# A change to a kernel

A Trainium2 kernel in Tile for eight cores. Each change is traced through the code before it is run; then its result is given, and at the end why.

## The inputs

From the reference program:

~~~python
kernel_name = 'mk_xattn_ffn_d1_seqx_r2_861f9f'
~~~

The reference program's inputs, by name, type and shape, before any split over the cores:

~~~text
x: bfloat16 [2, 2048, 512]
ctx_1024: bfloat16 [2, 77, 512]
L0_xattn_Wq: bfloat16 [512, 512]
L0_xattn_bq: bfloat16 [512]
L0_xattn_Wk: bfloat16 [512, 512]
L0_xattn_bk: bfloat16 [512]
L0_xattn_Wv: bfloat16 [512, 512]
L0_xattn_bv: bfloat16 [512]
L0_xattn_Wo: bfloat16 [512, 512]
L0_xattn_bo: bfloat16 [512]
L0_ffn_w_gate: bfloat16 [1408, 512]
L0_ffn_w_up: bfloat16 [1408, 512]
L0_ffn_w_down: bfloat16 [512, 1408]
~~~

## The kernel

This version passes the check below.

~~~python
import numpy as np
import ml_dtypes
import concourse.bass as bass
from concourse import mybir
from concourse.libnrt import get_dma_mask_from_physical, logical_to_physical_core_id
BF = mybir.dt.bfloat16
F32 = mybir.dt.float32
F16 = mybir.dt.float16
U16 = mybir.dt.uint16
A = mybir.AluOpType
AF = mybir.ActivationFunctionType
X = mybir.AxisListType.X
_ALL = ("core_a", "core_b", "hbm")
GROUP = [list(range(8))]
P = 128
NT = 4
D = 512
S = 77
H = 16
SB = 2.0 ** 14
RND = 1.5 * 2.0 ** 32
EPS = 1e-5
LPOOL = ()
HPOOL = ()
ORDER = """
ta0 ta1 bn0 tac0 bn1 ag0 bn2 sq0 ag1 rc0 bn3 sq1 ct ta2 xl0 ctc ag3 ta3 rc1 ag2 xt0 xl1 sq3 sq2 tac1 rc3 xt1
rc2 xl3 xc0 xl2 xt3 wr0 xc1 xt2 xc3 K xc2 ex wr1 Q3 xb1 ws0 kc ws1 wi0 Q0 xb2 qc3 wi1 wm0 xb3 W wm1 qc0 wc1 wm2
xb0 S3 vc Q2 wR0 mx32 wc0 mx30 Q1 qc2 wQ1 mx31 wm3 S0 qc1 wQ0 wR1 mx33 wQ2 S1 mx03 mx01 wt1 mx13 mx00 mt3 wt0
wtc1 mx10 mx02 mc3 wtc0 mx12 E3 mx11 wQ3 S2 X31 X33 mx23 mt0 mx22 X32 mt1 mx20 X30 wd mx21 mc1 mc0 V30 wdc V31
nr30 E1 nm30 nr31 nm31 mt2 X12 o3 mc2 X13 E2 oc3 X10 O3 X11 X21 X22 E0 X20 lb3 xr3 la3 X23 lv3 V10 lp3 X03 V11
nr10 V20 X02 nm10 V21 ln3 nr11 X00 nr20 nm11 X01 nr21 nm20 o1 xn3 nm21 V00 V01 oc1 nr00 o2 La3 si O1 nm00 Lb3
nr01 Lc3 nm01 oc2 Ld3 o0 Le3 xr1 O2 lb1 oc0 Lf3 la1 lv1 lp1 l3 xr2 lb2 O0 lc3 ln1 la2 lv2 xn1 lp2 G320 La1 xr0
G300 lb0 sg32 Lb1 G311 ln2 la0 Lc1 sg30 lv0 Ld1 xn2 lp0 G301 Le1 Lf1 G331 ln0 gm30 xn0 La2 l1 G321 lc1 La0 G330
Lb2 gm32 Lc2 G121 Lb0 sg33 Ld2 Lc0 G111 Le2 Ld0 G101 gm33 Le0 Ha31 G120 G131 Lf0 sg12 Hb31 Lf2 G100 Hc31 gm12
G110 Hd31 sg10 He31 G130 gm10 sg11 Hf31 l0 sg13 l2 gm11 G310 lc0 gm13 lc2 Ha10 G031 sg31 Ha11 G200 G210 gm31
sg20 Hb11 Hb10 Ha30 G230 sg21 G221 Hc10 sg23 Hb30 Hc11 G020 Hd10 Hd11 G201 He10 sg02 Hc30 G211 He11 Hd30 G001
Hf11 gm21 G021 gm20 He30 G220 Ha20 G000 gm02 sg22 Hf30 G231 sg00 Hb20 gm22 h31 Hc20 gm23 h30 hc31 Hd20 G010
Ha21 hc30 G030 sg01 gm00 D301 He20 sg03 Hb21 Hf10 G011 Hc21 Hf20 h11 gm01 h10 hc11 Hd21 h20 Ha00 D300 hc10 D310
gm03 hc20 Hb00 He21 D10 Hc00 Ha01 Hf21 D20 Hd00 Hb01 yo30 Hc01 h21 He00 Hd01 D11 hc21 Hf00 He01 Hf01 h00 yo1
D21 hc00 h01 yo2 D00 hc01 D01 D311 yo0 yo31
"""
def input_shard_spec():
    rows = (_ALL, None)
    blk = (("core_b", "hbm"), "core_a")
    return {
        "x": ("core_a", ("core_b", "hbm"), None),
        "ctx_1024": ("core_a", None, None),
        "L0_xattn_Wq": blk,
        "L0_xattn_Wk": blk,
        "L0_xattn_Wv": blk,
        "L0_xattn_Wo": blk,
        "L0_ffn_w_gate": rows,
        "L0_ffn_w_up": rows,
        "L0_ffn_w_down": rows,
    }
def kernel(tc, ins, outs):
    nc = tc.nc
    v, act, pe, pool = nc.vector, nc.scalar, nc.tensor, nc.gpsimd
    out = outs[0]
    x = ins["x"]
    cst_np = np.zeros((P, 128 + 4 * S + 32), np.float32)
    cst_np[:, 0:128] = np.eye(P)
    for g in range(4):
        for m in range(4):
            cst_np[32 * g + m, 128 + m * S:128 + (m + 1) * S] = -1.0
        cst_np[32 * g:32 * g + 32, 128 + 4 * S:] = np.eye(32)
    tri = np.where(np.arange(S)[None, :] > np.arange(P)[:, None], -1e30, 0.0)
    mask_np = np.zeros((8, P, 4, S), np.float32)
    for r in (0, 4):
        mask_np[r, :, 0, :] = tri
        for g in range(4):
            for c in range(3):
                mask_np[r, 32 * g:32 * g + 32, 1 + c, :] = tri[32 * c:32 * c + 32]
    cst_d = nc.inline_tensor(cst_np.astype(ml_dtypes.bfloat16), name="cst_c")
    mask_d = nc.inline_tensor(mask_np.reshape(8, P, 4 * S).astype(ml_dtypes.bfloat16), name="mask_c")
    from contextlib import ExitStack
    with ExitStack() as st:
        cp = st.enter_context(tc.sbuf_pool(name="const", bufs=1))
        bank = st.enter_context(tc.psum_pool(name="bank", bufs=8))
        def bankt():
            return bank.tile([P, 512], F32, name="bankt")
        mmt = bankt
        def trt():
            return bankt()[:].bitcast(BF)
        cst = cp.tile([P, 128 + 4 * S + 32], BF, name="cst")
        ident = cst[:, 0:128]
        negsel = cst[:, 128:128 + 4 * S].rearrange("p (m s) -> p m s", m=4)
        id32 = cst[:, 128 + 4 * S:]
        xt = cp.tile([P, NT, D], BF, name="xt")
        wa = cp.tile([P, 4, 256], BF, name="wa")
        ctx = cp.tile([S, D], BF, name="ctx")
        bqk = cp.tile([8, 128], BF, name="bqk")
        bvb = cp.tile([S, D], BF, name="bvb")
        bob = cp.tile([P, D], BF, name="bob")
        mask = cp.tile([P, 4, S], BF, name="mask")
        w = cp.tile([P, 2240], BF, name="w")
        gu = w[:, 0:1536].rearrange("p (g k) -> p g k", g=3)
        eps = cp.tile([P, 1], F32, name="eps")
        scr = cp.tile([P, 1], F32, name="scr")
        v.memset(eps[:], EPS)
        wg, wu, wd = ins["L0_ffn_w_gate"], ins["L0_ffn_w_up"], ins["L0_ffn_w_down"]
        act.dma_start(out=wa[:, 0, :], in_=ins["L0_xattn_Wq"][:, :])
        act.activation(scr[:], eps[:], AF.Sqrt)
        nc.sync.dma_start(out=cst[:], in_=cst_d[:, :])
        nc.sync.dma_start(out=wa[:, 1, :], in_=ins["L0_xattn_Wk"][:, :])
        for t0, t1 in ((0, 1), (1, 2), (2, 4)):
            nc.sync.dma_start(out=xt[:, t0:t1, :], in_=x[0, t0 * P:t1 * P, :].rearrange("(t p) d -> p t d", p=P))
        nc.sync.dma_start(out=ctx[:], in_=ins["ctx_1024"][0])
        for i, b in enumerate(("bq", "bk")):
            nc.sync.dma_start(out=bqk[4 * i:4 * i + 4, :], in_=ins["L0_xattn_" + b][:].rearrange("(m p) -> m p", m=4))
        nc.sync.dma_start(out=wa[:, 2, :], in_=ins["L0_xattn_Wv"][:, :])
        nc.sync.dma_start(out=wa[:, 3, :], in_=ins["L0_xattn_Wo"][:, :])
        pool.memset(w[96:128, 1024:1536], 0.0)
        nc.sync.dma_start(out=gu[:, 0, :], in_=wg[0:128, :])
        nc.sync.dma_start(out=gu[0:48, 1, :], in_=wg[128:176, :])
        nc.sync.dma_start(out=gu[48:128, 1, :], in_=wu[0:80, :])
        nc.sync.dma_start(out=gu[0:96, 2, :], in_=wu[80:176, :])
        pid = nc.sync.partition_id()
        nc.sync.dma_start(out=mask[:].rearrange("p c s -> p (c s)"),
                          in_=mask_d[bass.ds(pid, 1), :, :].rearrange("o p s -> (o p) s"))
        nc.sync.dma_start(out=w[0:64, 1536:2240], in_=wd[:, 0:704])
        nc.sync.dma_start(out=w[64:128, 1536:2240], in_=wd[:, 704:1408])
        nc.sync.dma_start(out=bvb[:], in_=ins["L0_xattn_bv"][:].unsqueeze(0).broadcast_to([S, D]))
        nc.sync.dma_start(out=bob[:], in_=ins["L0_xattn_bo"][:].unsqueeze(0).broadcast_to([P, D]))
        mhalf = cp.tile([P, 1], F32, name="mhalf")
        pool.memset(mhalf[:], -0.5)
        vaug = cp.tile([S, H, 33], BF, name="vaug")
        pool.memset(vaug[:, :, 32:33], 1.0)
        mx = cp.tile([P, NT, 4, 32], BF, name="mx")
        pool.memset(mx[:], 0.0)
        eng = mybir.EngineType
        rot = st.enter_context(tc.sbuf_pool(name="rot", bufs=3))
        st.enter_context(tc.manual_schedule(engines={eng.PE, eng.Activation, eng.DVE, eng.Pool}))
        fns = {}
        T = {}
        def step(name):
            def reg(f):
                fns[name] = f
                return f
            return reg
        def gather(pairs):
            with tc.collective(replica_groups=GROUP, shared_outs=[d[:] for d, _ in pairs], sems=len(pairs)) as cc:
                for (dst, src), recv in zip(pairs, cc.sems):
                    inc = cc.remote_dma_broadcast_einops(dst[:], src[:], remote_sem=recv, repeat="R p n -> S p R n")
                    cc.wait_inc(recv, inc, acquire=[dst[:]])
        def transposes(name, src, n=4):
            T[name] = trt()
            for c in range(n):
                pe.transpose(T[name][:, c * 128:(c + 1) * 128], src[:, c * 128:(c + 1) * 128], ident)
        def four(ap):
            return ap[:, 0:512].rearrange("p (c n) -> p c n", c=4)
        slab_a = [cp.tile([P, 512], BF, name=f"slab_a{j}") for j in range(2)]
        wall_a = [cp.tile([P, 8, 512], BF, name=f"wall_a{j}") for j in range(2)]
        @step("ta")
        def _(i):
            if i % 2 == 0:
                T["ta", i // 2] = trt()
            for c in range(2):
                k = (i % 2 * 2 + c) * 128
                pe.transpose(T["ta", i // 2][:, k:k + 128], wa[:, i, c * 128:(c + 1) * 128], ident)
        @step("tac")
        def _(j):
            act.copy(slab_a[j][:], T["ta", j][:, 0:512])
            T["tac", j] = True
            if ("tac", 1 - j) in T:
                gather(list(zip(wall_a, slab_a)))
        def wslice(i, kc, m=None):
            k = (i % 2 * 2 + kc % 2) * 128
            a = kc // 2 * 4
            wall = wall_a[i // 2]
            if m is None:
                return wall[:, a:a + 4, k:k + 128]
            return wall[:, a + m, k:k + 128]
        xlnT = cp.tile([P, 4, D], BF, name="xlnT")
        st1 = cp.tile([P, NT, 6], F32, name="st1")
        mv1 = cp.tile([P, NT, 2], F32, name="mv1")
        sd1 = cp.tile([P, NT], F32, name="sd1")
        rstd1 = cp.tile([P, NT], F32, name="rstd1")
        xln = cp.tile([P, NT, D], BF, name="xln")
        step("bn")(lambda t: v.bn_stats(st1[:, t, :], xt[:, t, :]))
        step("ag")(lambda t: v.bn_aggr(mv1[:, t, :], st1[:, t, :]))
        step("sq")(lambda t: act.activation(sd1[:, t:t + 1], mv1[:, t, 1:2], AF.Sqrt, bias=eps[:]))
        step("rc")(lambda t: v.reciprocal(rstd1[:, t:t + 1], sd1[:, t:t + 1]))
        step("xl")(lambda t: v.tensor_scalar(xln[:, t, :], xt[:, t, :], mv1[:, t, 0:1], rstd1[:, t:t + 1], op0=A.subtract, op1=A.mult))
        step("xt")(lambda t: transposes(("x", t), xln[:, t]))
        step("xc")(lambda t: act.copy(xlnT[:, :, t * 128:(t + 1) * 128], four(T["x", t])))
        ctxT = cp.tile([P, 4, S], BF, name="ctxT")
        bqkT = cp.tile([P, 8], F32, name="bqkT")
        isq = float(1.0 / np.sqrt(32.0))
        @step("ct")
        def _():
            T["c"] = trt()
            for c in range(4):
                pe.transpose(T["c"][:, c * 128:c * 128 + S], ctx[:, c * 128:(c + 1) * 128], ident[0:S, 0:S])
            pe.transpose(T["c"][:, 512:520], bqk[:], ident[0:8, 0:8])
        @step("ctc")
        def _():
            act.copy(ctxT[:], four(T["c"])[:, :, 0:S])
            act.copy(bqkT[:], T["c"][:, 512:520])
        step("ex")(lambda: act.activation(scr[:], eps[:], AF.Exp))
        step("si")(lambda: act.activation(scr[:], eps[:], AF.Silu))
        kT = cp.tile([P, 4, S], BF, name="kT")
        qT = cp.tile([P, 4, D], BF, name="qT")
        @step("K")
        def _():
            ps = T["K"] = mmt()
            for m in range(4):
                for kc in range(4):
                    pe.matmul(ps[:, m * 128:m * 128 + S], wslice(1, kc, m), ctxT[:, kc, :], start=(kc == 0), stop=(kc == 3))
        step("kc")(lambda: v.tensor_tensor(kT[:], T["K"][:].rearrange("p (m s) -> p m s", m=4)[:, :, 0:S],
                                           bqkT[:, 4:8].unsqueeze(2).broadcast_to([P, 4, S]), A.add))
        @step("Q")
        def _(t):
            ps = T["Q", t] = mmt()
            for m in range(4):
                for kc in range(4):
                    pe.matmul(ps[:, m * 128:(m + 1) * 128], wslice(0, kc, m), xlnT[:, kc, t * 128:(t + 1) * 128], start=(kc == 0), stop=(kc == 3))
        @step("qc")
        def _(t):
            for m in range(4):
                act.activation(qT[:, m, t * 128:(t + 1) * 128], T["Q", t][:, m * 128:(m + 1) * 128], AF.Identity, bias=bqkT[:, m:m + 1])
        @step("W")
        def _():
            ps = T["W"] = mmt()
            for kc in range(4):
                pe.matmul(ps[0:S, :], ctxT[:, kc, :], wslice(2, kc), start=(kc == 0), stop=(kc == 3))
        step("vc")(lambda: v.tensor_tensor(vaug[:, :, 0:32], T["W"][0:S, :].rearrange("p (h d) -> p h d", h=H),
                                           bvb[:].rearrange("p (h d) -> p h d", h=H), A.add))
        nb = 140
        wam = cp.tile([P, nb], F32, name="wam")
        wsc = cp.tile([P, nb], BF, name="wsc")
        wsf = cp.tile([P, nb], F32, name="wsf")
        winv = cp.tile([P, nb], F32, name="winv")
        wy = cp.tile([P, 2240], F16, name="wy")
        wq = w
        part = (slice(0, 96), slice(96, 140))
        pcol = (slice(0, 1536), slice(1536, 2240))
        grp = ((0, 32), (32, 32), (64, 32), (96, 44))
        step("wr")(lambda j: v.tensor_reduce(wam[:, part[j]], w[:, pcol[j]].rearrange("p (b j) -> p b j", j=16), axis=X, op=A.max,
                                             apply_absolute_value=True))
        step("ws")(lambda j: v.tensor_scalar(wsf[:, part[j]], wam[:, part[j]], SB / 6.0, 1e-12 * SB, op0=A.mult, op1=A.max))
        step("wc")(lambda j: v.tensor_copy(wsc[:, part[j]], wsf[:, part[j]]))
        step("wi")(lambda j: v.reciprocal(winv[:, part[j]], wsf[:, part[j]]))
        step("wR")(lambda j: v.tensor_scalar(wy[:, pcol[j]].bitcast(U16), wy[:, pcol[j]].bitcast(U16), RND, -RND, op0=A.add, op1=A.add))
        @step("wm")
        def _(g):
            g0, n = grp[g]
            e = slice(g0 * 16, (g0 + n) * 16)
            v.tensor_tensor(wy[:, e].rearrange("p (j b) -> p b j", j=16), w[:, e].rearrange("p (b j) -> p b j", j=16),
                            winv[:, g0:g0 + n].unsqueeze(2).broadcast_to([P, n, 16]), A.mult)
        @step("wQ")
        def _(g):
            g0, n = grp[g]
            e = slice(g0 * 16, (g0 + n) * 16)
            v.tensor_tensor(wq[:, e].rearrange("p (j b) -> p j b", j=16), wy[:, e].rearrange("p (j b) -> p j b", j=16),
                            wsc[:, g0:g0 + n].unsqueeze(1).broadcast_to([P, 16, n]), A.mult)
        slab_g = cp.tile([P, 1408], BF, name="slab_g")
        wall_g = cp.tile([P, 8, 1408], BF, name="wall_g")
        slab_d = cp.tile([P, 704], BF, name="slab_d")
        wall_d = cp.tile([P, 8, 704], BF, name="wall_d")
        @step("wt")
        def _(cpair):
            ps = T["wt", cpair] = trt()
            for ci in range(2):
                c = cpair * 2 + ci
                for g in range(3):
                    n = 128 if g < 2 else 96
                    pe.transpose(ps[:, ci * 352 + g * 128: ci * 352 + g * 128 + n],
                                 wq[0:n, g * 512 + c * 128: g * 512 + (c + 1) * 128], ident[0:n, 0:n])
        @step("wtc")
        def _(cpair):
            act.copy(slab_g[:, cpair * 704:(cpair + 1) * 704], T["wt", cpair][:, 0:704])
            T["wtc", cpair] = True
            if ("wtc", 1 - cpair) in T:
                gather([(wall_g, slab_g)])
        @step("wd")
        def _():
            wdq = wq[:, 1536:2240]
            ps, pt = trt(), trt()
            T["wd"] = ps, pt
            for c in range(5):
                pe.transpose(ps[:, c * 64:(c + 1) * 64], wdq[0:64, c * 128:(c + 1) * 128], ident[0:64, 0:64])
            pe.transpose(ps[0:64, 320:384], wdq[0:64, 640:704], ident[0:64, 0:64])
            pe.transpose(pt[64:128, 0:64], wdq[64:128, 0:64], ident[64:128, 64:128])
            for c in range(5):
                pe.transpose(pt[:, (1 + c) * 64:(2 + c) * 64], wdq[64:128, 64 + c * 128:64 + (c + 1) * 128], ident[64:128, 64:128])
        @step("wdc")
        def _():
            ps, pt = T["wd"]
            act.copy(slab_d[:, 0:320], ps[:, 0:320])
            act.copy(slab_d[0:64, 320:384], ps[0:64, 320:384])
            act.copy(slab_d[64:128, 320:384], pt[64:128, 0:64])
            act.copy(slab_d[:, 384:704], pt[:, 64:384])
            gather([(wall_d, slab_d)])
        mT = cp.tile([P, D], BF, name="mT")
        pT = [cp.tile([S, 4, 4, 128], BF, name=f"pT{t}") for t in range(NT)]
        rbuf = cp.tile([P, NT, 8, D], BF, name="rbuf")
        x2b = cp.tile([P, NT, D], BF, name="x2b")
        xqT = cp.tile([P, NT, 4, 128], BF, name="xqT")
        tok = [slice(t * 128, (t + 1) * 128) for t in range(NT)]
        rg = [slice(32 * g, 32 * g + 32) for g in range(4)]
        def sb(shape, dt, name, t):
            small = int(np.prod(shape[1:])) < 200
            T[name, t] = cp.tile(shape, dt, name=f"{name}_{t}") if small else rot.tile(shape, dt, name=name)
            return T[name, t]
        @step("S")
        def _(t):
            ps = [bankt() for _ in range(4)]
            for g in range(4):
                T["S", t, g] = ps[g]
            if t == 0:
                for g in range(4):
                    pe.matmul(ps[g][:, 0:4 * S], ident, mask[:, 0].unsqueeze(1).broadcast_to([P, 4, S]), start=True, stop=False)
            for m in range(4):
                for g in range(4):
                    pe.matmul(ps[g][:, m * S:(m + 1) * S], qT[rg[g], m, tok[t]], kT[rg[g], m, :], start=(t > 0), stop=(t > 0 or m == 3))
        step("mx")(lambda t, g: v.tensor_reduce(mx[:, t, g, 0:4], T["S", t, g][:, 0:4 * S].rearrange("p (m s) -> p m s", m=4),
                                                axis=X, op=A.max))
        step("mt")(lambda t: transposes(("m", t), mx[:, t].rearrange("p g c -> p (g c)"), 1))
        step("mc")(lambda t: act.copy(mT[:, tok[t]], T["m", t][:, 0:128]))
        @step("E")
        def _(t):
            ps = [bankt() for _ in range(4)]
            for g in range(4):
                T["E", t, g] = ps[g]
            for m in range(4):
                c0 = m * 128
                for g in range(4):
                    pe.matmul(ps[g][0:S, c0:c0 + 128], kT[rg[g], m, :], qT[rg[g], m, tok[t]], start=True, stop=False)
                for g in range(4):
                    pe.matmul(ps[g][0:S, c0:c0 + 128], negsel[rg[g], m, :], mT[rg[g], tok[t]], start=False, stop=(t > 0))
                if t == 0:
                    for c in range(3):
                        for g in range(4):
                            pe.matmul(ps[g][0:S, c0 + 32 * c:c0 + 32 * c + 32], mask[rg[g], 1 + c, :], id32[rg[g], :],
                                      start=False, stop=(c == 2))
        step("X")(lambda t, g: act.activation(pT[t][:, g], T["E", t, g][0:S, :].rearrange("p (m n) -> p m n", m=4), AF.Exp, scale=isq))
        @step("V")
        def _(t, i):
            if i == 0:
                sb([P, D], BF, "ao", t)
                sb([P, H], F32, "rs", t)
            ps = T["V", t, i] = bankt()
            for k in range(8):
                h = 8 * i + k
                pe.matmul(ps[:, k * 33:k * 33 + 33], pT[t][:, h % 4, h // 4, :], vaug[:, h, :], start=True, stop=True)
        def av(t, i):
            return T["V", t, i][:, 0:264].rearrange("p (h e) -> p h e", h=8)
        step("nr")(lambda t, i: v.reciprocal(T["rs", t][:, 8 * i:8 * i + 8], av(t, i)[:, :, 32]))
        step("nm")(lambda t, i: v.tensor_tensor(T["ao", t][:, i * 256:(i + 1) * 256].rearrange("p (h d) -> p h d", h=8), av(t, i)[:, :, 0:32],
                                                T["rs", t][:, 8 * i:8 * i + 8].unsqueeze(2).broadcast_to([P, 8, 32]), A.mult))
        step("o")(lambda t: transposes(("o", t), T["ao", t]))
        step("oc")(lambda t: act.copy(sb([P, 4, 128], BF, "aoT", t)[:], four(T["o", t])))
        xb = cp.tile([P, NT, D], BF, name="xb")
        step("xb")(lambda t: pool.tensor_tensor(xb[:, t, :], xt[:, t, :], bob[:], A.add))
        @step("O")
        def _(t):
            ps = T["O", t] = mmt()
            pe.matmul(ps[:], ident, xb[:, t, :], start=True, stop=False)
            for kc in range(4):
                pe.matmul(ps[:], T["aoT", t][:, kc, :], wslice(3, kc), start=False, stop=(kc == 3))
        step("lb")(lambda t: v.bn_stats(sb([P, 6], F32, "st2", t)[:], T["O", t][:]))
        step("la")(lambda t: v.bn_aggr(sb([P, 2], F32, "mv2", t)[:], T["st2", t][:]))
        step("lv")(lambda t: v.tensor_scalar(sb([P, 1], F32, "ve", t)[:], T["mv2", t][:, 1:2], EPS, None, op0=A.add))
        step("lp")(lambda t: pool.tensor_tensor(sb([P, 1], F32, "rstd2", t)[:], T["ve", t][:], mhalf[:], A.pow))
        step("ln")(lambda t: v.scalar_tensor_tensor(sb([P, 1], F32, "nmr", t)[:], T["mv2", t][:, 0:1], -1.0, T["rstd2", t][:], A.mult, A.mult))
        step("xn")(lambda t: act.activation(sb([P, D], BF, "xn", t)[:].rearrange("p (j b) -> p b j", j=16),
                                            T["O", t][:].rearrange("p (b j) -> p b j", j=16),
                                            AF.Identity, bias=T["nmr", t][:], scale=T["rstd2", t][:]))
        step("xr")(lambda t: act.copy(x2b[:, t, :], T["O", t][:]))
        def jb(ap):
            return ap.rearrange("p (j b) -> p j b", j=16)
        def bc(ap, b):
            return ap.unsqueeze(1).broadcast_to([P, 16, b])
        def q_steps(pref, b, src, on_pool):
            def q0(*k):
                v.tensor_reduce(sb([P, b], F32, pref + "am", k)[:], src(*k)[:].rearrange("p (j b) -> p b j", j=16), axis=X, op=A.max,
                                apply_absolute_value=True)
            def q1(*k):
                v.tensor_scalar(sb([P, b], BF, pref + "sc", k)[:], T[pref + "am", k][:], SB / 6.0, 1e-12 * SB, op0=A.mult, op1=A.max)
            def q2(*k):
                with nc.allow_low_precision(reason="block scale kept in bf16"):
                    v.reciprocal(sb([P, b], BF, pref + "iv", k)[:], T[pref + "sc", k][:])
            def q3(*k):
                v.tensor_tensor(jb(sb([P, 16 * b], F16, pref + "y", k)[:]), jb(src(*k)[:]), bc(T[pref + "iv", k][:], b), A.mult)
            def q4(*k):
                y = T[pref + "y", k][:].bitcast(U16)
                v.tensor_scalar(y, y, RND, -RND, op0=A.add, op1=A.add)
            def q5(*k):
                e = pool if k[0] in on_pool else v
                e.tensor_tensor(jb(sb([P, 16 * b], BF, pref + "q", k)[:]), jb(T[pref + "y", k][:]), bc(T[pref + "sc", k][:], b), A.mult)
            for n, f in enumerate((q0, q1, q2, q3, q4, q5)):
                step(f"{pref}{'abcdef'[n]}")(f)
        q_steps("L", 32, lambda t: T["xn", t], LPOOL)
        step("l")(lambda t: transposes(("l", t), T["Lq", (t,)]))
        step("lc")(lambda t: act.copy(xqT[:, t], four(T["l", t])))
        @step("G")
        def _(t, rp, u):
            if rp % 2 == 0 and u == 0:
                sb([P, 704], BF, "h", (t, rp // 2))
            ps = T["G", t, rp, u] = bankt()
            for kc in range(4):
                pe.matmul(ps[:, 0:352], xqT[:, t, kc, :],
                          wall_g[:, 2 * rp:2 * rp + 2, kc * 352 + u * 176:kc * 352 + (u + 1) * 176],
                          start=(kc == 0), stop=(kc == 3))
        step("sg")(lambda t, rp: act.activation(sb([P, 352], BF, "sg", (t, rp))[:], T["G", t, rp, 0][:, 0:352], AF.Silu))
        @step("gm")
        def _(t, rp):
            b0 = (rp % 2) * 22
            dst = jb(T["h", (t, rp // 2)][:])[:, :, b0:b0 + 22].rearrange("p j b -> p b j")
            v.tensor_tensor(dst, T["G", t, rp, 1][:, 0:352].rearrange("p (b j) -> p b j", j=16),
                            T["sg", (t, rp)][:].rearrange("p (b j) -> p b j", j=16), A.mult)
        q_steps("H", 44, lambda t, i: T["h", (t, i)], HPOOL)
        @step("h")
        def _(t, i):
            q = T["Hq", (t, i)]
            pt = T["ht", t, i] = trt()
            if i == 0:
                for c in range(5):
                    pe.transpose(pt[:, c * 128:(c + 1) * 128], q[:, c * 128:(c + 1) * 128], ident)
            else:
                pe.transpose(pt[0:64, 0:128], T["Hq", (t, 0)][:, 640:704], ident)
                pe.transpose(pt[64:128, 0:128], q[:, 0:64], ident)
                for c in range(5):
                    pe.transpose(pt[:, (c + 1) * 128:(c + 2) * 128], q[:, 64 + c * 128:64 + (c + 1) * 128], ident)
        step("hc")(lambda t, i: act.copy(sb([P, 6, 128], BF, "hT", (t, i))[:, 0:5 + i],
                                         T["ht", t, i][:, 0:640 + 128 * i].rearrange("p (c n) -> p c n", n=128)))
        @step("D")
        def _(t, i, c=None):
            cols = slice(0, D) if c is None else slice(c * 256, c * 256 + 256)
            nblk = slice(0, 8) if c is None else slice(4 * c, 4 * c + 4)
            if i == 0:
                T["D", t, c] = mmt()
            ps = T["D", t, c][:, 0:cols.stop - cols.start]
            for b in range(5 + i):
                k = (5 * i + b) * 64
                pe.matmul(ps, T["hT", (t, i)][:, b, :], wall_d[:, nblk, k:k + 64], start=(i == 0 and b == 0), stop=(i == 1 and b == 5))
        @step("yo")
        def _(t, c=None):
            cols = slice(0, D) if c is None else slice(c * 256, c * 256 + 256)
            y = cp.tile([P, cols.stop - cols.start], BF, name=f"y{t}_{c}")
            v.tensor_tensor(y[:], T["D", t, c][:, 0:cols.stop - cols.start], x2b[:, t, cols], A.add)
            send(t, c or 0, cols, y)
        coll = tc.collective(replica_groups=GROUP, shared_outs=[rbuf[:]], sems=NT + 1)
        cc_out = []
        def send(t, k, cols, y):
            if not cc_out:
                cc_out.append(st.enter_context(coll))
            cc = cc_out[0]
            sem = cc.sems[t + k]
            o = out.rearrange("a (r t p) d -> t p (a r) d", r=4, p=P)[t]
            for arm in tc.SwitchCoreId([eng.Pool, eng.SP], n=128):
                r = arm.logical % 8
                base = arm.logical - r
                tgt = logical_to_physical_core_id(base)
                if r:
                    cc.remote_dma(rbuf[:, t, r, cols], y[:], remote_sem=sem, pid=tgt % 8,
                                  routing_id=arm.pa.rid, dma_engine_mask=get_dma_mask_from_physical(int(arm) % 128, tgt))
                else:
                    tot = sum(get_dma_mask_from_physical(logical_to_physical_core_id(base + j), tgt).bit_count() for j in range(1, 8))
                    cc.wait_entry_barrier(synchronizes=[rbuf[:]])
                    cc.wait_inc(sem, tot, acquire=[rbuf[:, t, :, cols]])
                    nc.sync.dma_start(out=o[:, 0, cols], in_=y[:])
                    nc.sync.dma_start(out=o[:, 1:8, cols], in_=rbuf[:, t, 1:8, cols])
        for item in ORDER.split():
            name = item.rstrip("0123456789")
            fns[name](*[int(c) for c in item[len(name):]])
~~~

## The check

Each version is built for the chip and then run in the instruction-level simulator with its race detector on. The run must end, and the outputs must be finite and agree with the reference within bounds. A version can fail by a data race, a semaphore race, a deadlock, NaN or inf, wrong values, a read of memory that it has not written, or a refusal by the build. The simulator fills memory that was never written with NaN and refuses most reads of bytes that still belong to an earlier tile. Tile gives a tile its slot at its first write; tiles of one tag take their slots in the order in which the code first writes them, while other ready work may be reordered; a deadlock over slots is found when the kernel is built.

## Change 1, to the kernel above

~~~diff
--- before.py
+++ after.py
@@ -21,23 +21,25 @@
 RND = 1.5 * 2.0 ** 32
 EPS = 1e-5
 LPOOL = ()
-HPOOL = ()
+HPOOL = (0, 1, 2)
+GMODE = (0, 0, 0, 0)
+YACT = (0, 0, 0, 0)
 ORDER = """
-ta0 ta1 bn0 tac0 bn1 ag0 bn2 sq0 ag1 rc0 bn3 sq1 ct ta2 xl0 ctc ag3 ta3 rc1 ag2 xt0 xl1 sq3 sq2 tac1 rc3 xt1
-rc2 xl3 xc0 xl2 xt3 wr0 xc1 xt2 xc3 K xc2 ex wr1 Q3 xb1 ws0 kc ws1 wi0 Q0 xb2 qc3 wi1 wm0 xb3 W wm1 qc0 wc1 wm2
-xb0 S3 vc Q2 wR0 mx32 wc0 mx30 Q1 qc2 wQ1 mx31 wm3 S0 qc1 wQ0 wR1 mx33 wQ2 S1 mx03 mx01 wt1 mx13 mx00 mt3 wt0
-wtc1 mx10 mx02 mc3 wtc0 mx12 E3 mx11 wQ3 S2 X31 X33 mx23 mt0 mx22 X32 mt1 mx20 X30 wd mx21 mc1 mc0 V30 wdc V31
-nr30 E1 nm30 nr31 nm31 mt2 X12 o3 mc2 X13 E2 oc3 X10 O3 X11 X21 X22 E0 X20 lb3 xr3 la3 X23 lv3 V10 lp3 X03 V11
-nr10 V20 X02 nm10 V21 ln3 nr11 X00 nr20 nm11 X01 nr21 nm20 o1 xn3 nm21 V00 V01 oc1 nr00 o2 La3 si O1 nm00 Lb3
-nr01 Lc3 nm01 oc2 Ld3 o0 Le3 xr1 O2 lb1 oc0 Lf3 la1 lv1 lp1 l3 xr2 lb2 O0 lc3 ln1 la2 lv2 xn1 lp2 G320 La1 xr0
-G300 lb0 sg32 Lb1 G311 ln2 la0 Lc1 sg30 lv0 Ld1 xn2 lp0 G301 Le1 Lf1 G331 ln0 gm30 xn0 La2 l1 G321 lc1 La0 G330
-Lb2 gm32 Lc2 G121 Lb0 sg33 Ld2 Lc0 G111 Le2 Ld0 G101 gm33 Le0 Ha31 G120 G131 Lf0 sg12 Hb31 Lf2 G100 Hc31 gm12
-G110 Hd31 sg10 He31 G130 gm10 sg11 Hf31 l0 sg13 l2 gm11 G310 lc0 gm13 lc2 Ha10 G031 sg31 Ha11 G200 G210 gm31
-sg20 Hb11 Hb10 Ha30 G230 sg21 G221 Hc10 sg23 Hb30 Hc11 G020 Hd10 Hd11 G201 He10 sg02 Hc30 G211 He11 Hd30 G001
-Hf11 gm21 G021 gm20 He30 G220 Ha20 G000 gm02 sg22 Hf30 G231 sg00 Hb20 gm22 h31 Hc20 gm23 h30 hc31 Hd20 G010
-Ha21 hc30 G030 sg01 gm00 D301 He20 sg03 Hb21 Hf10 G011 Hc21 Hf20 h11 gm01 h10 hc11 Hd21 h20 Ha00 D300 hc10 D310
-gm03 hc20 Hb00 He21 D10 Hc00 Ha01 Hf21 D20 Hd00 Hb01 yo30 Hc01 h21 He00 Hd01 D11 hc21 Hf00 He01 Hf01 h00 yo1
-D21 hc00 h01 yo2 D00 hc01 D01 D311 yo0 yo31
+ta0 ta1 tac0 bn0 bn1 ta2 ag0 ta3 ag1 sq0 sq1 tac1 rc0 rc1 xl0 xl1 xt0 bn3 xt1 xc0 bn2 ct xc1 ag3 Q0 ag2 sq3 ctc
+rc3 xl3 sq2 Q1 rc2 qc0 xl2 wr0 xt3 qc1 xt2 K xc3 wr1 xc2 xb3 Q3 ex kc ws0 ws1 xb1 wi0 S0 wc1 qc3 wc0 wm0 xb0
+wm2 Q2 mx03 xb2 mx02 W qc2 mx01 mx00 S1 wm1 mt0 vc mc0 wR0 E0 mx11 mx12 wQ0 mx10 X01 wQ1 X02 mx13 S2 wQ2 X03
+mt1 wi1 wt1 X00 mx22 wt0 mc1 mx21 wtc1 V00 mx23 V01 mx20 wtc0 E1 nr01 nr00 wm3 mt2 nm00 X10 nm01 X13 wR1 o0 X11
+wQ3 S3 oc0 mx31 mc2 X12 O0 mx30 mx33 mx32 E2 xr0 lb0 V10 la0 lv0 V11 X21 mt3 lp0 nr10 X20 nm10 nr11 ln0 X23 wd
+nm11 xn0 o1 X22 La0 mc3 wdc V20 Lb0 E3 Lc0 nr20 oc1 Ld0 nm20 V21 O1 X33 Le0 nr21 Lf0 X32 nm21 X30 l0 X31 o2 lb1
+lc0 V30 la1 V31 xr1 lv1 G021 nr30 lp1 si nm30 nr31 G000 nm31 ln1 o3 xn1 G010 oc3 La1 G020 sg00 oc2 Lb1 O3 Lc1
+sg01 Ld1 sg02 Le1 gm02 O2 xr3 Lf1 lb3 l1 la3 lv3 G030 xr2 lb2 lp3 lc1 G031 la2 ln3 lv2 sg03 lp2 xn3 G101 gm03
+ln2 G121 La3 xn2 Ha01 G131 G130 Lb3 La2 Lc3 G100 Hb01 sg13 Lb2 Ld3 G011 Lc2 sg10 gm13 G110 Ld2 gm10 G120 Le2
+gm01 sg11 Lf2 G111 sg12 Le3 Hc01 l2 Lf3 G001 gm12 lc2 gm11 l3 G201 Ha11 lc3 G231 Ha10 G200 Hb11 Hd01 G301 gm00
+sg20 He01 Ha00 G310 Hf01 G221 Hc11 sg31 Hb00 Hb10 Hd11 G311 Hc00 Hc10 G210 Hd00 gm31 G320 sg21 He00 Hd10 G211
+Hf00 sg32 He11 He10 G220 gm20 gm21 G230 Hf11 sg22 Ha20 h00 sg23 h01 gm22 hc00 G331 Hb20 Hf10 gm23 hc01 Hc20 D00
+Ha21 Hd20 D01 Hb21 He20 Hc21 Hf20 Hd21 He21 h11 yo0 h10 Hf21 hc11 G321 hc10 G330 gm32 G300 sg33 h21 gm33 sg30
+h20 Ha31 hc21 D10 hc20 gm30 Hb31 Ha30 D11 Hc31 Hb30 Hd31 Hc30 D20 yo1 Hd30 D21 He31 He30 Hf31 Hf30 h31 yo2 h30
+hc31 hc30 D301 D300 D310 D311 yo30 yo31
 """
 def input_shard_spec():
     rows = (_ALL, None)
@@ -103,13 +105,14 @@
         act.activation(scr[:], eps[:], AF.Sqrt)
         nc.sync.dma_start(out=cst[:], in_=cst_d[:, :])
         nc.sync.dma_start(out=wa[:, 1, :], in_=ins["L0_xattn_Wk"][:, :])
-        for t0, t1 in ((0, 1), (1, 2), (2, 4)):
-            nc.sync.dma_start(out=xt[:, t0:t1, :], in_=x[0, t0 * P:t1 * P, :].rearrange("(t p) d -> p t d", p=P))
+        for t in range(2):
+            nc.sync.dma_start(out=xt[:, t, :], in_=x[0, t * P:(t + 1) * P, :])
+        nc.sync.dma_start(out=wa[:, 2, :], in_=ins["L0_xattn_Wv"][:, :])
+        nc.sync.dma_start(out=wa[:, 3, :], in_=ins["L0_xattn_Wo"][:, :])
         nc.sync.dma_start(out=ctx[:], in_=ins["ctx_1024"][0])
+        nc.sync.dma_start(out=xt[:, 2:4, :], in_=x[0, 2 * P:4 * P, :].rearrange("(t p) d -> p t d", p=P))
         for i, b in enumerate(("bq", "bk")):
             nc.sync.dma_start(out=bqk[4 * i:4 * i + 4, :], in_=ins["L0_xattn_" + b][:].rearrange("(m p) -> m p", m=4))
-        nc.sync.dma_start(out=wa[:, 2, :], in_=ins["L0_xattn_Wv"][:, :])
-        nc.sync.dma_start(out=wa[:, 3, :], in_=ins["L0_xattn_Wo"][:, :])
         pool.memset(w[96:128, 1024:1536], 0.0)
         nc.sync.dma_start(out=gu[:, 0, :], in_=wg[0:128, :])
         nc.sync.dma_start(out=gu[0:48, 1, :], in_=wg[128:176, :])
@@ -129,6 +132,7 @@
         mx = cp.tile([P, NT, 4, 32], BF, name="mx")
         pool.memset(mx[:], 0.0)
         eng = mybir.EngineType
+        BUFS = dict(h=6, sg=6, up=6, Hy=4, Hq=4, hT=4)
         rot = st.enter_context(tc.sbuf_pool(name="rot", bufs=3))
         st.enter_context(tc.manual_schedule(engines={eng.PE, eng.Activation, eng.DVE, eng.Pool}))
         fns = {}
@@ -294,14 +298,14 @@
             gather([(wall_d, slab_d)])
         mT = cp.tile([P, D], BF, name="mT")
         pT = [cp.tile([S, 4, 4, 128], BF, name=f"pT{t}") for t in range(NT)]
-        rbuf = cp.tile([P, NT, 8, D], BF, name="rbuf")
+        rbuf = [cp.tile([P, 7, n], BF, name=f"rbuf{k}") for k, n in enumerate((D, D, D, 256, 256))]
         x2b = cp.tile([P, NT, D], BF, name="x2b")
         xqT = cp.tile([P, NT, 4, 128], BF, name="xqT")
         tok = [slice(t * 128, (t + 1) * 128) for t in range(NT)]
         rg = [slice(32 * g, 32 * g + 32) for g in range(4)]
         def sb(shape, dt, name, t):
             small = int(np.prod(shape[1:])) < 200
-            T[name, t] = cp.tile(shape, dt, name=f"{name}_{t}") if small else rot.tile(shape, dt, name=name)
+            T[name, t] = cp.tile(shape, dt, name=f"{name}_{t}") if small else rot.tile(shape, dt, name=name, bufs=BUFS.get(name, 3))
             return T[name, t]
         @step("S")
         def _(t):
@@ -351,7 +355,7 @@
                                                 T["rs", t][:, 8 * i:8 * i + 8].unsqueeze(2).broadcast_to([P, 8, 32]), A.mult))
         step("o")(lambda t: transposes(("o", t), T["ao", t]))
         step("oc")(lambda t: act.copy(sb([P, 4, 128], BF, "aoT", t)[:], four(T["o", t])))
-        xb = cp.tile([P, NT, D], BF, name="xb")
+        xb = xt
         step("xb")(lambda t: pool.tensor_tensor(xb[:, t, :], xt[:, t, :], bob[:], A.add))
         @step("O")
         def _(t):
@@ -396,19 +400,21 @@
         step("lc")(lambda t: act.copy(xqT[:, t], four(T["l", t])))
         @step("G")
         def _(t, rp, u):
-            if rp % 2 == 0 and u == 0:
-                sb([P, 704], BF, "h", (t, rp // 2))
             ps = T["G", t, rp, u] = bankt()
             for kc in range(4):
                 pe.matmul(ps[:, 0:352], xqT[:, t, kc, :],
                           wall_g[:, 2 * rp:2 * rp + 2, kc * 352 + u * 176:kc * 352 + (u + 1) * 176],
                           start=(kc == 0), stop=(kc == 3))
         step("sg")(lambda t, rp: act.activation(sb([P, 352], BF, "sg", (t, rp))[:], T["G", t, rp, 0][:, 0:352], AF.Silu))
+        step("gu")(lambda t, rp: act.copy(sb([P, 352], BF, "up", (t, rp))[:], T["G", t, rp, 1][:, 0:352]))
         @step("gm")
         def _(t, rp):
             b0 = (rp % 2) * 22
+            if ("h", (t, rp // 2)) not in T:
+                sb([P, 704], BF, "h", (t, rp // 2))
             dst = jb(T["h", (t, rp // 2)][:])[:, :, b0:b0 + 22].rearrange("p j b -> p b j")
-            v.tensor_tensor(dst, T["G", t, rp, 1][:, 0:352].rearrange("p (b j) -> p b j", j=16),
+            up = T["up", (t, rp)][:] if GMODE[t] else T["G", t, rp, 1][:, 0:352]
+            (pool if GMODE[t] == 2 else v).tensor_tensor(dst, up.rearrange("p (b j) -> p b j", j=16),
                             T["sg", (t, rp)][:].rearrange("p (b j) -> p b j", j=16), A.mult)
         q_steps("H", 44, lambda t, i: T["h", (t, i)], HPOOL)
         @step("h")
@@ -432,36 +438,43 @@
             if i == 0:
                 T["D", t, c] = mmt()
             ps = T["D", t, c][:, 0:cols.stop - cols.start]
+            if i == 0 and YACT[t]:
+                pe.matmul(ps, ident, x2b[:, t, cols], start=True, stop=False)
             for b in range(5 + i):
                 k = (5 * i + b) * 64
-                pe.matmul(ps, T["hT", (t, i)][:, b, :], wall_d[:, nblk, k:k + 64], start=(i == 0 and b == 0), stop=(i == 1 and b == 5))
+                pe.matmul(ps, T["hT", (t, i)][:, b, :], wall_d[:, nblk, k:k + 64], start=(i == 0 and b == 0 and not YACT[t]), stop=(i == 1 and b == 5))
         @step("yo")
         def _(t, c=None):
             cols = slice(0, D) if c is None else slice(c * 256, c * 256 + 256)
             y = cp.tile([P, cols.stop - cols.start], BF, name=f"y{t}_{c}")
-            v.tensor_tensor(y[:], T["D", t, c][:, 0:cols.stop - cols.start], x2b[:, t, cols], A.add)
+            ps = T["D", t, c][:, 0:cols.stop - cols.start]
+            if YACT[t]:
+                act.copy(y[:], ps)
+            else:
+                v.tensor_tensor(y[:], ps, x2b[:, t, cols], A.add)
             send(t, c or 0, cols, y)
-        coll = tc.collective(replica_groups=GROUP, shared_outs=[rbuf[:]], sems=NT + 1)
+        coll = tc.collective(replica_groups=GROUP, shared_outs=[b[:] for b in rbuf], sems=NT + 1)
         cc_out = []
         def send(t, k, cols, y):
             if not cc_out:
                 cc_out.append(st.enter_context(coll))
             cc = cc_out[0]
             sem = cc.sems[t + k]
+            rb = rbuf[t + k]
             o = out.rearrange("a (r t p) d -> t p (a r) d", r=4, p=P)[t]
             for arm in tc.SwitchCoreId([eng.Pool, eng.SP], n=128):
                 r = arm.logical % 8
                 base = arm.logical - r
                 tgt = logical_to_physical_core_id(base)
                 if r:
-                    cc.remote_dma(rbuf[:, t, r, cols], y[:], remote_sem=sem, pid=tgt % 8,
+                    cc.remote_dma(rb[:, r - 1, :], y[:], remote_sem=sem, pid=tgt % 8,
                                   routing_id=arm.pa.rid, dma_engine_mask=get_dma_mask_from_physical(int(arm) % 128, tgt))
                 else:
                     tot = sum(get_dma_mask_from_physical(logical_to_physical_core_id(base + j), tgt).bit_count() for j in range(1, 8))
-                    cc.wait_entry_barrier(synchronizes=[rbuf[:]])
-                    cc.wait_inc(sem, tot, acquire=[rbuf[:, t, :, cols]])
+                    cc.wait_entry_barrier(synchronizes=[rb[:]])
+                    cc.wait_inc(sem, tot, acquire=[rb[:]])
                     nc.sync.dma_start(out=o[:, 0, cols], in_=y[:])
-                    nc.sync.dma_start(out=o[:, 1:8, cols], in_=rbuf[:, t, 1:8, cols])
+                    nc.sync.dma_start(out=o[:, 1:8, cols], in_=rb[:])
         for item in ORDER.split():
             name = item.rstrip("0123456789")
             fns[name](*[int(c) for c in item[len(name):]])
~~~

### Trace

1. The diff in order.
 - `HPOOL = (0, 1, 2)` moves step `Hf` of t=0..2 to Pool. `GMODE` and `YACT` are all zero. `ORDER` is rewritten, which affects PSUM tag `bankt` (8 banks) and the `rot` tags.
 - The input DMAs of `xt` and `wa` are reordered on the sync queue.
 - `BUFS` sets 6 slots for h, sg and up, and 4 for Hy, Hq and hT.
 - `rbuf` becomes five tiles `[P, 7, n]`.
 - `xb = xt` makes the bias add in place.
 - `h` is created in `gm`; step `gu` is registered.
 - `D` and `yo` gain `YACT` branches.
 - `send` uses `rb = rbuf[t + k]`.

2. Dead branches. `GMODE[t]` is 0, so `up` is the PSUM slice and the engine is `v`; Pool never receives a PSUM operand. `gu` does not occur in `ORDER`, so tag `up` is never created. `YACT[t]` is 0, so `start=(i == 0 and b == 0 and not YACT[t])` equals the old flag.

3. Do the new DMAs still fill everything? `xt[:, 0]` and `xt[:, 1]` are loaded separately, `xt[:, 2:4]` together; `wa` 0..3 are each loaded once. All are traced before the steps that read them, so Tile places the waits. Shapes are `[128, 512]` on both sides of the single loads.

4. Does `xb = xt` destroy x before it is normalised? Readers of `xt[:, t]` are `bn` and `xl`. In `ORDER`, xl0 and xl1 come before xt0, xl3 follows rc3, and xl2 follows qc0. The writes xb3, xb1, xb0, xb2 come after xc2, hence after every `xl`. Step `xt` transposes `xln`, not `xt`. The WAR from DVE to Pool is a tracked tile access. Every `O(t)` comes later than its `xb`, so it reads x + bias. Input and output access patterns are identical.

5. PSUM slots: could an allocation need a bank whose release stands later? Live banks after each item:
 - Opening: ta0 1, tac0 0, ta2 1, tac1 0, xt0 1, xt1 2, xc0 1, ct 2, xc1 1, Q0 2, ctc 1, Q1 2, qc0 1, xt3 2, qc1 1, xt2 2, K 3, xc3 2, xc2 1, Q3 2, kc 1, S0 5, qc3 4, Q2 5.
 - mx03 and mx02 give 3, W 4, qc2 3, mx01 and mx00 1, S1 5, mt0 6, vc 5, mc0 4, E0 8. This is the peak: four S1 and four E0, exactly eight.
 - mx11, mx12, mx10, X01, X02, mx13 bring it to 2; S2 6, X03 5, mt1 6, wt1 7, X00 6, mx22 5, wt0 6, mc1 5, mx21 4, wtc1 3, V00 4, mx23 3, V01 4, mx20 3, wtc0 2, E1 6, mt2 7, nm00 6.
 - X10 to X13 with nm01 give 3, o0 4, X11 3, S3 7, oc0 6, then down to 1 (O0). E2 5, V10 6, V11 7, X21 6, mt3 7, X20 6, nm10 5, X23 4, wd (two tiles) 6, nm11 5, xn0 4, o1 5, X22 4, mc3 3, wdc 1.
 - V20 2, E3 6; after oc1 and nm20 4, V21 5, O1 6. The G section peaks at 6 (G210, G320, G211, G220). At the end D300, D301, h31 and h30 coexist with few others.
 No allocation exceeds eight with all releases earlier in `ORDER`, so program order itself is a valid schedule.

6. Does each step have its inputs earlier? The bqkT writer `ctc` precedes qc0 and K's `ctxT` read. All four X of each t precede V: X00 before V00, X12 before V10, X22 before V20, X31 before V30. `mt` follows the fourth `mx` each time. wR0 follows wm0, wm2 and wm1; wQ0..2 follow wc0; wt1 follows wQ2; wi1 precedes wm3, then wR1, wQ3, wd. vc precedes V00. All 32 G items occur, each t after its `lc`; each `gm` follows its `sg` and its u=1 matmul. Ha01 follows gm02 and gm03; Ha10 follows gm10 and gm11; Ha00 follows gm01 and gm00; Ha31 follows gm32 and gm33. No half of `h` is read unwritten.

7. Can `h`, created in `gm`, be missing? The guard `("h", (t, rp // 2)) not in T` fires on whichever half comes first: gm02 makes (0,1), gm13 (1,1), gm10 (1,0), gm01 (0,0). gm31 makes (3,0), after Hd01 and Hd11. At most 4 or 5 live against 6.

8. Other rotating tags. sg: 00, 01, 03, then 13 and 10 give 4 at most against 6. Hy: Hd11, Hd00, Hd10 give 3 against 4. Hq: Hf01, Hf00, Hf11 give 3; h01 frees two, then Hf10; Hf20 gives 3; h11 and h10 free two before Hf21. hT: hc11, hc10, hc21 give 3, D10 makes it 2, hc20 3. xn, Ly, Lq, ao and aoT stay within 3. h11 and h21 come before h10 and h20, yet `T["Hq", (t, 0)]` exists by then: Hf10 and Hf20 are earlier.

9. `Hf` on Pool: F16 times bf16 broadcast into bf16, all SBUF; of the memories, the Trainium skill bars GpSimd from PSUM only. Producers and consumers are DVE and PE, so the cross-engine waits come from Tile. Hy slots are freed by Pool, whose order is xb, lp, Hf as in `ORDER`.

10. Does Pool hang at `send`? After yo0, Pool holds only Hf21 before later sends. On core 0 `cc.wait_inc(sem, tot, ...)` may hold its stream until the peers' yo0 data arrive. Peers need core 0's walls, all gathered long before, and the collective's entry, not core 0's Hf21. No cycle.

11. Receive buffers: core r writes `rb[:, r - 1, :]`, r=1..7, indices 0..6 of 7. yo0, yo1, yo2 use k=0 with widths 512; yo30 and yo31 use indices 3 and 4 with width 256. Semaphores t+k are 0..4, one per buffer, each awaited once at the full `tot`. Output `o[:, 1:8, cols]` is 7 wide and matches `rb[:]`. `wait_entry_barrier(synchronizes=[rb[:]])` names the buffer then acquired.

12. Space per partition: fixed tiles excluding `rbuf` and y about 119,600 bytes; `rbuf` 7·2·2048 = 28,672; y 4096; total about 152,400. Rot: 5·3·1024 = 15,360, h 8448, sg 4224, Hy and Hq 11,264, hT 6144, together 45,440. Small tiles are near 5,300 and padding a few hundred. The sum is about 203,500 against about 208 KiB, leaving about 9 KiB.

13. Weighing: the riskiest new access is the in-place `xb` write into `xt`, closed by every `xl` standing earlier in `ORDER` as a tracked read. The tightest count is E0 at exactly eight banks, closed by `vc` and `mc0` before it. What remains open is the unseen collective helper's treatment of a barrier per buffer. The forecast is a pass.

Verdict before the run: it passes the check (chance of passing: 87 in 100).

### Result

The version passed the check.

## Why change 1 passed

A near version deadlocked:

~~~text
concourse.bass_interp.DeadlockException: Deadlock detected!
Tile h_1092 (needed by I-1093, InstTensorTensor from kernel.py::416) is waiting for a slot of tag 'h' (without tag= or offset=, a tile's tag is its name) of pool 'rot' (bufs=3); all of that tag's slots are held by h_1075, h_1084, h_968.
Tile sg_1103 (needed by I-1104, InstActivation from kernel.py::407) is waiting for a slot of tag 'sg' (without tag= or offset=, a tile's tag is its name) of pool 'rot' (bufs=3); all of that tag's slots are held by sg_1094, sg_947, sg_961.
If the tiles on a line above must be live at the same time, raise bufs= for their tag or give some of them another tag.
[cut]
~~~

From that version to this one:

~~~diff
--- before.py
+++ after.py
@@ -133,4 +133,5 @@
         pool.memset(mx[:], 0.0)
         eng = mybir.EngineType
+        BUFS = dict(h=6, sg=6, up=6, Hy=4, Hq=4, hT=4)
         rot = st.enter_context(tc.sbuf_pool(name="rot", bufs=3))
         st.enter_context(tc.manual_schedule(engines={eng.PE, eng.Activation, eng.DVE, eng.Pool}))
@@ -305,5 +306,5 @@
         def sb(shape, dt, name, t):
             small = int(np.prod(shape[1:])) < 200
-            T[name, t] = cp.tile(shape, dt, name=f"{name}_{t}") if small else rot.tile(shape, dt, name=name)
+            T[name, t] = cp.tile(shape, dt, name=f"{name}_{t}") if small else rot.tile(shape, dt, name=name, bufs=BUFS.get(name, 3))
             return T[name, t]
         @step("S")
@@ -355,5 +356,5 @@
         step("o")(lambda t: transposes(("o", t), T["ao", t]))
         step("oc")(lambda t: act.copy(sb([P, 4, 128], BF, "aoT", t)[:], four(T["o", t])))
-        xb = cp.tile([P, NT, D], BF, name="xb")
+        xb = xt
         step("xb")(lambda t: pool.tensor_tensor(xb[:, t, :], xt[:, t, :], bob[:], A.add))
         @step("O")
~~~

The easiest place to break is the number of `h` tiles alive at `gm01` in the new `ORDER`. Each `gm` that first touches a half writes a new `h`, and only that half's `Hd`, its last reader, releases it. Before `gm01`, `gm02` has written the tile of (0,1), `gm13` that of (1,1) and `gm10` that of (1,0). No `Hd` has come yet: the first, `Hd01`, stands after `gm01` on the same DVE sequence. `gm01` needs a fourth tile, for (0,0), and four is the peak.

With `bufs=3` this closes on itself: DVE waits at `gm01` for a slot that `Hd01`, behind it, would free. The near run says so: `h_1092`, needed by I-1093, an InstTensorTensor, finds all slots held by `h_1075`, `h_1084` and `h_968`. These are likely the three halves named above. The `sg_1103` line is likely a consequence: `sg12` finds `sg00`, `sg01` and `sg11` unread, because `gm01` and what follows it cannot run.

`BUFS = dict(h=6, ...)`, passed by `bufs=BUFS.get(name, 3)`, gives six slots against four. The rule comes from the message and the slot order in the code. Raising `h` alone: not run.

On a chip. No chip run of this version is shown, and a pass in the simulator leaves that open.

The trace in hindsight. The forecast was right. Step 7, with step 8 for `sg`, decided it.

Step 5, "D300, D301, h31 and h30 coexist", is false: `hc31` and `hc30` precede `D301` and `D300`, so the transposed tiles are already released. Step 7, "At most 4 or 5 live", is loose rather than false: the peak is 4, at `gm01`. Step 9, "Hy slots are freed by Pool", is true only for t=0..2: `HPOOL` lacks 3, so `Hf31` and `Hf30` run on DVE and free theirs there. Step 10, "may hold its stream", is false: by default `cc.wait_inc` executes nothing and holds no engine; later accesses to the buffers in `acquire=` wait.

Step 13 left the barrier per buffer open, resting on the unseen helper; the pass settles that for this simulator. In step 12 "Small tiles are near 5,300" is too high: they come to 4,272 bytes before padding. The sum still stays below 208 KiB when recounted.

To carry over. When a new step order interleaves more halves before their last readers, count the live tiles of each rotating tag at every first write, and check that the releasing read does not stand behind that write on the same engine.
